# A change to a kernel

A Trainium2 kernel in raw Bass. Each change is traced through the code before it is run; then its result is given, and at the end why.

## The inputs

From the reference program:

~~~python
kernel_name = 'mk_macaron_d2_jaxref_r8_5292e3'
~~~

The reference program's inputs, by name, type and shape:

~~~text
L0_attn_x: float32 [2, 512, 512]
L0_attn_norm_w: float32 [512]
L0_attn_in_proj_w: float32 [18560, 512]
L0_attn_conv_w: float32 [10240, 4]
L0_attn_conv_b: float32 [10240]
L0_attn_dt_bias: float32 [128]
L0_attn_A_log: float32 [128]
L0_attn_Dp: float32 [128]
L0_attn_gnorm_w: float32 [8192]
L0_attn_out_proj_w: float32 [512, 8192]
L0_ffn_w1: int32 [5504, 64]
L0_ffn_s1: float32 [11008]
L0_ffn_w2: int32 [5504, 64]
L0_ffn_s2: float32 [11008]
L0_ffn_w3: int32 [5504, 64]
L0_ffn_s3: float32 [11008]
L1_attn_Wq: float32 [512, 512]
L1_attn_Wk: float32 [128, 512]
L1_attn_Wv: float32 [128, 512]
L1_attn_Wo: float32 [512, 512]
L1_ffn_Wq: float32 [64, 512]
L1_ffn_Wr: float32 [48, 64]
L1_ffn_aux_keys: float32 [128, 64]
L1_ffn_aux_values: float32 [128, 512]
L1_ffn_Wvd: float32 [32, 512]
L1_ffn_Wvu: float32 [512, 32]
L1_ffn_Wu1: float32 [128, 512]
L1_ffn_bu1: float32 [128]
L1_ffn_Wu2: float32 [1, 128]
L1_ffn_bu2: float32 [1]
L1_ffn_gate_w1: float32 []
L1_ffn_gate_bias: float32 []
L1_ffn_log_rel: float32 [128]
~~~

## The kernel

This version passes the check below. Parts that the changes do not touch are left out, as marked.

~~~python
import itertools
import math
from contextlib import ExitStack
import numpy as np
import concourse.bass as bass
from concourse import mybir
from concourse.alu_op_type import AluOpType as ALU
F32 = mybir.dt.float32
F32R = mybir.dt.float32r
I32 = mybir.dt.int32
ACT = mybir.ActivationFunctionType
AX = mybir.AxisListType
P = 128
SEQS, SEQ, D = 2, 512, 512
TOK = SEQS * SEQ
NT = TOK // P
DT = D // P
EPS = 1e-5
HID = 1376
FT = -(-HID // P)
HEADS, HD, GROUPS, STATE, TAPS, CHUNK = 128, 64, 8, 128, 4, 128
INNER = HEADS * HD
# ... lines 23 to 27 left out
BOT, RDIM, NSLOT, VB, UH = 64, 48, 128, 32, 128
class Chip:
    def __init__(self, nc, ctx, prefix):
        self.nc, self.ctx, self.prefix, self.sems = nc, ctx, prefix, []
        ctx.callback(self.leave)
    def leave(self):
        self.nc.clear_and_free_semaphores(self.sems)
        self.nc.all_engine_barrier()
    def sb(self, name, shape, dtype=F32):
        return self.ctx.enter_context(self.nc.sbuf_tensor(self.prefix + name, shape, dtype))
    def pair(self, name, shape):
        return Pair(self.sb(name + "_hi", shape, F32R), self.sb(name + "_lo", shape, F32R))
    def sem(self, name):
        self.sems.append(self.nc.alloc_semaphore(name=self.prefix + name))
        return self.sems[-1]
class Pair:
    def __init__(self, hi, lo):
        self.hi, self.lo, self.hi_read = hi, lo, hi[:].bitcast(F32)
def matmul3(e, out, wh, wl, mh, ml, start, stop):
    e.matmul(out, wh, ml, start=start, stop=False)
    e.matmul(out, wh, mh, start=False, stop=False)
    return e.matmul(out, wl, mh, start=False, stop=stop)
class Chain:
    def __init__(self, eng, sem, base=0):
        self.eng, self.sem, self.base, self.n = eng, sem, base, 0
    def step(self, ins):
        ins.then_inc(self.sem, 1)
        self.n += 1
    def wait(self):
        self.eng.wait_ge(self.sem, self.base + self.n)
    def link(self, ins):
        self.step(ins)
        self.wait()
def norm_transpose(nc, g, name, dst, xn, rms_w=None, var_out=None, sync=None,
                   pool_end=None, act_start=None):
    x, ps, ident, nhalf = g["x"], g["ps"], g["ident"], g["nhalf"]
    with ExitStack() as ctx:
        c = Chip(nc, ctx, name)
        st = c.sb("st", [P, NT, 6])
        mv = c.sb("mv", [P, NT, 2])
        ve = c.sb("ve", [P, NT])
        rstd = c.sb("rstd", [P, NT])
# ... lines 70 to 72 left out
        xr = c.sb("xr", [P, NT, D]) if rms_w is not None else xn
# ... lines 74 to 76 left out
            lo_ready = (c.sem(s) for s in ("var_ready", "rstd_ready", "xn_ready", "ss_ready", "r2_ready",
                                           "xr_ready", "t_done", "t_used", "dve", "v2", "hi_ready", "lo_ready"))
# ... lines 79 to 82 left out
        with nc.Block() as block:
            @block.sync
            def _(e):
                if sync is not None:
                    sync(e)
# ... lines 88 to 166 left out
            def _(e):
                for t in range(NT):
                    e.wait_ge(xr_ready if rms_w is not None else xn_ready, t + 1)
                    if t >= 2:
                        e.wait_ge(t_used, t - 1)
                    for a in range(DT):
                        last = e.transpose(ps[t % 2][:, a * P:(a + 1) * P], xr[:, t, a * P:(a + 1) * P],
# ... lines 174 to 186 stand in the diff
        deq = c.sb("deq", [P, 2, 512])
# ... lines 188 to 198 stand in the diff
        def rows(f):
            return P if f < FT - 1 else FTAIL
        def tile(u):
            return (u % 2, u // 2) if u < 2 * FT else (2, u - 2 * FT)
        def loads(u):
            m, f = tile(u)
# ... lines 205 to 210 stand in the diff
                return t[0:rows(f), :]
            return t[:, 0:DT * rows(f)].rearrange("p (a n) -> p a n", a=DT)
        with nc.Block() as block:
            @block.sync
            def _(e):
                e.dma_start(shifts[:], d["shifts"]).then_inc(sh_in, 16)
                for u in range(NW):
# ... lines 218 to 229 left out
                    else:
                        e.dma_start(rv, d["w2"][f * P:f * P + r, :]).then_inc(raw_in[n], 16)
                        for q in range(r // 32):
                            e.dma_start(sv[32 * q:32 * q + 32], d["s2"][4 * f + q].partition_broadcast(32)
# ... lines 234 to 241 stand in the diff
                    e.wait_ge(raw_in[n], arrived(u))
                    parts = [(view(raw[:, n, :], u), 0)] if m < 2 else \
                        [(raw[0:r, n, :].rearrange("p (n k) -> p n k", k=4)[:, :, k], k + 1) for k in range(4)]
                    for v, k in parts:
                        e.tensor_scalar(v, v, shifts[0:r, k, 0:1], shifts[0:r, k, 1:2],
                                        ALU.logical_shift_left, ALU.arith_shift_right).then_inc(shifted, 1)
                    done[0] += len(parts)
                    e.wait_ge(shifted, done[0])
                    if u >= 2:
# ... lines 251 to 258 stand in the diff
                        dequantize(u)
                    for h in range(2):
                        n = 2 * f + h
                        bank = 4 * (f % 2) + 2 + h
                        e.wait_ge(silued, n + 1)
                        e.wait_ge(b_done, n + 1)
                        e.tensor_tensor(hf[0:r, h, :], ps[bank][0:r, :], sil[0:r, h, :], ALU.mult
                                        ).then_inc(hf_ready, 1)
                        e.wait_ge(hh_hi, n + 1)
                        e.tensor_tensor(hh.lo[0:r, f, h * SEQ:(h + 1) * SEQ], hf[0:r, h, :],
                                        hh.hi_read[0:r, f, h * SEQ:(h + 1) * SEQ], ALU.subtract
                                        ).then_inc(hh_lo, 1)
                for u in range(2 * FT + 4, NW):
                    dequantize(u)
                for t in range(NT):
                    e.wait_ge(o_done, t + 1)
                    e.scalar_tensor_tensor(x[:, t, :], ps[t], 0.5, x[:, t, :], ALU.mult, ALU.add
# ... lines 276 to 281 stand in the diff
                                    view(w.hi_read[:, u % NS, :], u), ALU.subtract).then_inc(w_lo, 1)
            @block.scalar
            def _(e):
                def split(u):
                    e.wait_ge(deq_ready, u + 1)
                    if u >= NS:
# ... lines 288 to 295 stand in the diff
                        n = 2 * f + h
                        e.wait_ge(a_done, n + 1)
                        if f:
                            e.wait_ge(hf_ready, n - 1)
                        e.activation(sil[0:r, h, :], ps[4 * (f % 2) + h][0:r, :], ACT.Silu).then_inc(silued, 1)
                    for h in range(2):
                        n = 2 * f + h
                        e.wait_ge(hf_ready, n + 1)
                        e.copy(hh.hi[0:r, f, h * SEQ:(h + 1) * SEQ], hf[0:r, h, :]).then_inc(hh_hi, 1)
                        split(2 * f + 4 + h)
                for u in range(2 * FT + 4, NW):
# ... lines 307 to 339 stand in the diff
    NH_T = NT // 2
    HT = TOK // 2
# ... lines 342 to 344 left out
    with ExitStack() as ctx:
        c = Chip(nc, ctx, name)
        hT = c.sb("hT", [P, DT, TOK])
        xn = c.sb("xn", [P, NT, D])
        st, mv = c.sb("st", [P, NT, 6]), c.sb("mv", [P, NT, 2])
        ve, rstd, var, vh = (c.sb(n, [P, NT]) for n in ("ve", "rstd", "var", "vh"))
        ra, rb = c.sb("ra", [P, NT]), c.sb("rb", [P, NT])
# ... lines 352 to 360 left out
        rs, rep, at = (c.sb(n, [P, NT, NSLOT]) for n in ("rs", "rep", "at"))
# ... lines 362 to 365 left out
        s1, s2, gate, msk, fac = (c.sb(n, [P, NT]) for n in ("s1", "s2", "gate", "msk", "fac"))
# ... lines 367 to 378 left out
        def half(h):
            return slice(h * NH_T, (h + 1) * NH_T)
# ... lines 381 to 401 left out
            def _(e):
                e.memset(qT[BOT:BOT + 1, :], 1.0).then_inc(row_set, 1)
                e.wait_ge(row_set, 1)
                for h in range(2):
                    e.wait_ge(var_ready, h + 1)
                    e.tensor_tensor(rstd[:, half(h)], ve[:, half(h)], nhalf[:, 0:NH_T], ALU.pow
                                    ).then_inc(rstd_ready, 1)
            @block.tensor
            def _(e):
                def turn(t):
                    e.wait_ge(xn_ready, t + 1)
                    if t >= 2:
                        e.wait_ge(t_used, t - 1)
                    for a in range(DT):
                        last = e.transpose(ps[t % 2][:, a * P:(a + 1) * P], xn[:, t, a * P:(a + 1) * P], ident[:])
                    last.then_inc(t_done, 1)
# ... lines 418 to 503 left out
                def residual(h):
                    for t in range(h * NH_T, (h + 1) * NH_T):
                        e.activation(x[:, t, :], x[:, t, :], ACT.Identity, scale=ra[:, t:t + 1], bias=rb[:, t:t + 1]
                                     ).then_inc(resid, 1)
# ... lines 508 to 640 left out
def attention(nc, g, name):
    x, ps, psum, d, ident = g["x"], g["ps"], g["psum"], g["dram"], g["ident"]
# ... lines 643 to 650 left out
    STEPS = [(b, qt) for qt in reversed(range(QT)) for b in range(SEQS)]
    NS = len(STEPS)
# ... lines 653 to 657 left out
        hT = c.sb("hT", [P, DT, TOK])
# ... lines 659 to 664 left out
        w_in, sel_in, sel_cut, sel_ready, mask_ready = (c.sem(s) for s in (
            "w_in", "sel_in", "sel_cut", "sel_ready", "mask_ready"))
        with ExitStack() as pre:
            xn = pre.enter_context(nc.sbuf_tensor(name + "xn", [P, NT, D], F32))
# ... lines 669 to 760 left out
            def _(e):
                e.memset(neg[:].bitcast(F32), -1.0).then_inc(neg_set, 1)
                e.memset(v[:], 0.0).then_inc(v_set, 1)
                e.wait_ge(v_set, 1)
                e.memset(v[:, :, :, :, ONE], 1.0).then_inc(v_set, 1)
# ... lines 766 to 1032 left out
UNITS = GROUPS * GT
HALF = SEQ // 2
# ... lines 1035 to 1037 left out
        tiles = [("B", 0), ("C", 0), ("h", 0), ("h", 1), ("g", 0)]
# ... lines 1039 to 1058 left out
        self.active = {t: n for n, t in enumerate(order)}
# ... lines 1060 to 1064 left out
def mamba(nc, g, name):
    x, ps, psum, d, ident, ones, nhalf = (g[n] for n in ("x", "ps", "psum", "dram", "ident", "ones", "nhalf"))
    plan = Plan()
    NRAW, NSPLIT = 4, 4
    with ExitStack() as ctx:
        c_ = Chip(nc, ctx, name)
        hT = c_.pair("hT", [P, DT, TOK])
        ts = c_.sb("ts", [P, NT, 2, HEADS])
# ... lines 1073 to 1090 stand in the diff
        cw = c_.sb("cw", [P, GROUPS, 2 + GT, TAPS + 1])
        dgn = c_.sb("dgn", [P, GROUPS, GT, 2])
        hid = c_.sb("hid", [P, 3, SEQS, SEQ])
        bc = c_.sb("bc", [P, 2, SEQS, SEQ])
        gate = c_.sb("gate", [P, 2, SEQS, SEQ])
        z = c_.sb("z", [P, GT, SEQS, SEQ])
        ssq = c_.sb("ssq", [P, SEQS, SEQ])
        zs = c_.pair("zs", [P, 2, SEQ])
        A = c_.sb("A", [P, 2, 2, SEQ])
# ... lines 1100 to 1103 left out
        hcw = c_.sb("hcw", [P, 2 * SEQS, P])
        Eb = c_.sb("Eb", [P, 2, SEQS, HALF])
        yo = c_.sb("yo", [P, SEQS, HALF])
# ... lines 1107 to 1113 stand in the diff
        free = [c_.sem(f"free{i}") for i in range(2)]
        raw_in = [c_.sem(f"raw_in{i}") for i in range(NRAW)]
        A_in = [c_.sem(f"A_in{i}") for i in range(2)]
        E_in = [c_.sem(f"E_in{i}") for i in range(2)]
# ... lines 1118 to 1135 left out
        with nc.Block() as block:
            @block.sync
            def _(e):
# ... lines 1139 to 1142 left out
                def load(k):
                    if k >= len(plan.tiles):
                        return
                    if k >= NRAW:
                        e.wait_ge(s["w_lo"], k - NRAW + 1)
                    src = source(*plan.tiles[k])
                    dst = raw[:, k % NRAW, :]
                    if len(src.shape) == 3:
                        dst = dst.rearrange("p (a n) -> p a n", a=DT)
                    e.dma_start(dst, src).then_inc(raw_in[k % NRAW], 16)
                def load_sums(m):
                    if m >= 2 * UNITS:
                        return
                    if m >= 2:
                        e.wait_ge(s["sub_a"] if m % 2 else s["sub_d"], m // 2)
                        if m % 2:
                            e.wait_ge(s["sub_p"], m // 2)
                    ap = bass.AP(tensor=a_dram.tensor, offset=m // 2 * 2 * TOK + m % 2 * SEQ,
                                 ap=[[0, P], [TOK, 2], [1, SEQ]])
                    e.dma_start(A[:, m % 2], ap).then_inc(A_in[m % 2], 16)
                def load_starts(u):
                    if u >= UNITS:
                        return
                    if u >= 2:
                        e.wait_ge(s["yo_ready"], u - 1)
                    for h in range(2):
# ... lines 1169 to 1188 stand in the diff
                load_sums(3)
                load_sums(4)
                for u in range(UNITS):
# ... lines 1192 to 1203 left out
                        load(plan.tile["B", grp + 1] + 8)
                        load(plan.tile["C", grp + 1] + 8)
# ... lines 1206 to 1209 left out
            def _(e):
# ... lines 1211 to 1245 left out
                def turn(u):
                    begin("t", u)
                    e.wait_ge(s["active"], plan.active["h", u] + 1)
                    out = banks("t", u)
                    for b in range(SEQS):
                        for n in range(4):
                            c, j = divmod(n, 2)
                            last = e.transpose(out[:, c, (2 * b + j) * P:(2 * b + j + 1) * P],
                                               hid[:, u % 3, b, n * P:(n + 1) * P], ident[:])
# ... lines 1255 to 1260 stand in the diff
                            e.wait_ge(s["out_read"], 8 * (u // GT) - 3)
                    for b in range(SEQS):
# ... lines 1263 to 1304 left out
                def out_part(grp, p, i):
# ... lines 1306 to 1311 left out
                    for t in range(4):
                        if i == 0 and p == 1:
                            e.wait_ge(s["out_read"], 8 * grp + t + 1)
                        sl = (slice(None), q % 2, slice(t * P, (t + 1) * P))
# ... lines 1316 to 1324 stand in the diff
                turn_b(0)
                for u in range(UNITS):
# ... lines 1327 to 1355 left out
            def _(e):
# ... lines 1357 to 1362 left out
                def split(k):
                    if k >= len(plan.tiles):
                        return
                    e.wait_ge(raw_in[k % NRAW], 16 * (k // NRAW + 1))
                    e.copy(w.hi[:, k % NSPLIT, :], raw[:, k % NRAW, :]).then_inc(s["w_hi"], 1)
                def newest_tap(kind, n):
                    e.wait_ge(*filled(kind, n))
                    if kind == "h" and n >= 3:
                        e.wait_ge(s["skipped"], n - 2)
                    grp, i = taps(kind, n)
                    e.activation(target(kind, n), banks(kind, n), ACT.Identity, bias=cw[:, grp, i, TAPS:TAPS + 1],
                                 scale=cw[:, grp, i, TAPS - 1:TAPS]).then_inc(s["tapped"], 1)
                    split(plan.tile[kind, n] + 4)
# ... lines 1376 to 1422 left out
                def z_part(grp, p, i):
# ... lines 1424 to 1427 left out
                    e.activation(zs.hi[:, q % 2, :], z[:, i, p, :], ACT.Copy, scale=dgn[:, grp, i, 1:2]
                                 ).then_inc(s["z_hi"], 1)
# ... lines 1430 to 1439 stand in the diff
                gate_silu(0)
                all_differences(1)
                decay(0)
                decay(1)
                turned_b(0)
                for u in range(UNITS):
# ... lines 1446 to 1482 left out
            def _(e):
# ... lines 1484 to 1511 left out
                def gate_product(u):
# ... lines 1513 to 1515 left out
                    e.tensor_tensor(t, t, gate[:, u % 2], ALU.mult).then_inc(s["gated"], 1)
                def add_squares(u):
                    e.wait_ge(s["squared"], u + 1)
                    if u % GT == 0:
                        return
# ... lines 1521 to 1526 stand in the diff
                to_end(0)
                differences(1)
                for u in range(UNITS):
                    grp, i = divmod(u, GT)
                    more = grp + 1 < GROUPS
# ... lines 1532 to 1545 left out
                        low(plan.tile["B", grp + 1] + 4)
                        low(plan.tile["C", grp + 1] + 4)
# ... lines 1548 to 1552 left out
                                e.tensor_tensor(rstd[:], sv[:], nhalf[:, 0:NT], ALU.pow).then_inc(s["rstd_ready"], 1)
            @block.vector
            def _(e):
                ch = Chain(e, s["dve"])
                def convolve(kind, n, which=(1, 2, 3)):
# ... lines 1558 to 1561 left out
                    for k in which:
                        if k > 1:
                            ch.wait()
                        ins = e.scalar_tensor_tensor(t[:, :, k:], banks(kind, n)[:, :, :SEQ - k],
# ... lines 1566 to 1613 left out
                def z_low(grp, p, i):
                    q = part(grp, p, i)
                    e.wait_ge(s["z_hi"], q + 1)
                    e.scalar_tensor_tensor(zs.lo[:, q % 2, :], z[:, i, p, :], dgn[:, grp, i, 1:2],
                                           zs.hi_read[:, q % 2, :], ALU.mult, ALU.subtract).then_inc(s["z_lo"], 1)
                def means(grp):
                    e.wait_ge(*filled("sum", grp))
                    e.tensor_scalar(sv[:], banks("sum", grp)[:, 0, 0:NT], 1.0 / GW, EPS, ALU.mult, ALU.add
                                    ).then_inc(free[pair_of("sum", grp)], 1)
# ... lines 1623 to 1636 stand in the diff
                e.wait_ge(s["const_in"], CONST_IN)
                masked(0, 0)
# ... lines 1639 to 1641 left out
                for u in range(UNITS):
# ... lines 1643 to 1680 left out
                    if more:
                        products(2 * u + 3)
# ... lines 1683 to 1782 stand in the diff
        c = Chip(nc, ctx, "s_")
        g = {"dram": d, "x": c.sb("x", [P, NT, D]), "ident": c.sb("ident", [P, P]), "ones": c.sb("ones", [P, P]),
             "nhalf": c.sb("nhalf", [P, 16]),
             "psum": ctx.enter_context(nc.psum_tensor("psum", [P, 8, 512], F32))}
        g["ps"] = [g["psum"][:, i, :] for i in range(8)]
        loaded, stored, const = c.sem("loaded"), c.sem("stored"), c.sem("const")
        xv = d["x"].rearrange("(t p) n -> p t n", p=P)
        with nc.Block() as block:
            @block.sync
            def _(e):
                e.dma_start(g["x"][:], xv).then_inc(loaded, 16)
                e.dma_start(g["ident"][:], d["ident"]).then_inc(loaded, 16)
                e.wait_ge(loaded, 32)
            @block.gpsimd
            def _(e):
                e.memset(g["ones"][:], 1.0).then_inc(const, 1)
                e.memset(g["nhalf"][:], -0.5).then_inc(const, 1)
                e.wait_ge(const, 2)
        for n, s in enumerate(stages):
            STAGES[s](nc, g, f"{s}{n}_")
        with nc.Block() as block:
            @block.sync
            def _(e):
                e.dma_start(out.rearrange("(t p) n -> p t n", p=P), g["x"][:]).then_inc(stored, 16)
                e.wait_ge(stored, 16)
# ... lines 1808 to 1813 left out
    hi, lo = (0, 4), (28, 28)
# ... lines 1815 to 1837 left out
        for half in range(2):
# ... lines 1839 to 1900 left out
~~~

## The check

Each version is built for the chip and then run in the instruction-level simulator with its race detector on. The run must end, and the outputs must be finite and agree with the reference within bounds. A version can fail by a data race, a semaphore race, a deadlock, NaN or inf, wrong values, a read of memory that it has not written, or a refusal by the build. The simulator fills memory that was never written with NaN and refuses most reads of bytes that still belong to an earlier tile.

## Change 1, to the kernel above

~~~diff
--- before.py
+++ after.py
@@ -174,13 +174,13 @@
                                            ident[:])
                     last.then_inc(t_done, 1)
 def q4_ffn(nc, g, name):
-    x, ps, d = g["x"], g["ps"], g["dram"]
+    x, ps, d, ident, nhalf = g["x"], g["ps"], g["dram"], g["ident"], g["nhalf"]
+    HALF_T = NT // 2
     with ExitStack() as ctx:
         c = Chip(nc, ctx, name)
         hT = c.pair("hT", [P, DT, TOK])
-        with ExitStack() as pre:
-            xn = pre.enter_context(nc.sbuf_tensor(name + "xn", [P, NT, D], F32))
-            norm_transpose(nc, g, name + "n_", hT, xn)
+        st, mv = c.sb("st", [P, NT, 6]), c.sb("mv", [P, NT, 2])
+        ve, rstd = c.sb("ve", [P, NT]), c.sb("rstd", [P, NT])
         NS = 4
         raw = c.sb("raw", [P, 2, 512], I32)
         scl = c.sb("scl", [P, 2, 512])
@@ -188,11 +188,13 @@
         w = c.pair("w", [P, NS, 512])
         shifts = c.sb("shifts", [P, 5, 2], I32)
         hh = c.pair("hh", [P, FT, TOK])
+        xn = c.sb("xn", [P, HALF_T, D])
         hf = c.sb("hf", [P, 2, SEQ])
         sil = c.sb("sil", [P, 2, SEQ])
         sh_in, shifted, deq_ready, w_hi, w_lo, a_done, b_done, silued, hf_ready, hh_hi, hh_lo, w_used, o_done, \
-            x_done = (c.sem(s) for s in ("sh_in", "shifted", "deq_ready", "w_hi", "w_lo", "a_done", "b_done",
-                                         "silued", "hf_ready", "hh_hi", "hh_lo", "w_used", "o_done", "x_done"))
+            x_done, var_ready, rstd_ready, xn_ready, t_done, hT_hi, hT_lo, dve = (c.sem(s) for s in ("sh_in", "shifted", "deq_ready", "w_hi", "w_lo", "a_done", "b_done",
+                                         "silued", "hf_ready", "hh_hi", "hh_lo", "w_used", "o_done", "x_done",
+                                         "var_ready", "rstd_ready", "xn_ready", "t_done", "hT_hi", "hT_lo", "dve"))
         raw_in = [c.sem(f"raw_in{i}") for i in range(2)]
         FTAIL = HID - (FT - 1) * P
         NW = 3 * FT
@@ -205,6 +207,10 @@
             return 4 if m < 2 else 1 + (4 if f < FT - 1 else FTAIL // 32)
         def arrived(u):
             return 16 * sum(loads(v) for v in range(u % 2, u + 1, 2))
+        def half(h):
+            return slice(h * HALF_T, (h + 1) * HALF_T)
+        def turned(t):
+            return 4 + t % 4
         def view(t, u):
             m, f = tile(u)
             if m == 2:
@@ -234,8 +240,29 @@
                                         ).then_inc(raw_in[n], 16)
             @block.vector
             def _(e):
-                e.wait_ge(sh_in, 16)
+                ch = Chain(e, dve)
                 done = [0]
+                def statistics(h):
+                    for t in range(h * HALF_T, (h + 1) * HALF_T):
+                        ch.step(e.bn_stats(st[:, t, :], x[:, t, :]))
+                    ch.wait()
+                    for t in range(h * HALF_T, (h + 1) * HALF_T):
+                        ch.step(e.bn_aggr(mv[:, t, :], st[:, t, :]))
+                    ch.wait()
+                    e.tensor_scalar(ve[:, half(h)], mv[:, half(h), 1], EPS, None, ALU.add).then_inc(var_ready, 1)
+                def normalise(h):
+                    e.wait_ge(rstd_ready, h + 1)
+                    if h:
+                        e.wait_ge(t_done, HALF_T)
+                    for t in range(h * HALF_T, (h + 1) * HALF_T):
+                        e.tensor_scalar(xn[:, t % HALF_T, :], x[:, t, :], mv[:, t, 0:1], rstd[:, t:t + 1],
+                                        ALU.subtract, ALU.mult).then_inc(xn_ready, 1)
+                def low_rows(h):
+                    for t in range(h * HALF_T, (h + 1) * HALF_T):
+                        sl = (slice(None), slice(None), slice(t * P, (t + 1) * P))
+                        e.wait_ge(hT_hi, t + 1)
+                        e.tensor_tensor(hT.lo[sl], ps[turned(t)].rearrange("p (a n) -> p a n", a=DT),
+                                        hT.hi_read[sl], ALU.subtract).then_inc(hT_lo, 1)
                 def dequantize(u):
                     m, f = tile(u)
                     r, n = (P, u % 2) if m < 2 else (rows(f), u % 2)
@@ -251,8 +278,17 @@
                         e.wait_ge(w_lo, u - 1)
                     e.tensor_tensor(view(deq[:, n, :], u), view(raw[:, n, :], u), view(scl[:, n, :], u),
                                     ALU.mult).then_inc(deq_ready, 1)
-                for u in range(4):
-                    dequantize(u)
+                statistics(0)
+                statistics(1)
+                normalise(0)
+                e.wait_ge(sh_in, 16)
+                dequantize(0)
+                low_rows(0)
+                dequantize(1)
+                normalise(1)
+                low_rows(1)
+                dequantize(2)
+                dequantize(3)
                 for f in range(FT):
                     r = rows(f)
                     for u in (2 * f + 4, 2 * f + 5):
@@ -276,6 +312,10 @@
                                            ).then_inc(x_done, 1)
             @block.gpsimd
             def _(e):
+                for h in range(2):
+                    e.wait_ge(var_ready, h + 1)
+                    e.tensor_tensor(rstd[:, half(h)], ve[:, half(h)], nhalf[:, 0:HALF_T], ALU.pow
+                                    ).then_inc(rstd_ready, 1)
                 for u in range(NW):
                     e.wait_ge(w_hi, u + 1)
                     e.tensor_tensor(view(w.lo[:, u % NS, :], u), view(deq[:, u % 2, :], u),
@@ -288,8 +328,17 @@
                         m, f = tile(u - NS)
                         e.wait_ge((a_done, b_done, w_used)[m], 2 * f + 2 if m < 2 else f + 1)
                     e.copy(view(w.hi[:, u % NS, :], u), view(deq[:, u % 2, :], u)).then_inc(w_hi, 1)
-                for u in range(4):
-                    split(u)
+                def high_rows(h):
+                    for t in range(h * HALF_T, (h + 1) * HALF_T):
+                        e.wait_ge(t_done, t + 1)
+                        e.copy(hT.hi[:, :, t * P:(t + 1) * P], ps[turned(t)].rearrange("p (a n) -> p a n", a=DT)
+                               ).then_inc(hT_hi, 1)
+                split(0)
+                high_rows(0)
+                split(1)
+                high_rows(1)
+                split(2)
+                split(3)
                 for f in range(FT):
                     r = rows(f)
                     for h in range(2):
@@ -307,33 +356,52 @@
                     split(u)
             @block.tensor
             def _(e):
-                for f in range(FT):
-                    r = rows(f)
+                def turn(h):
+                    for t in range(h * HALF_T, (h + 1) * HALF_T):
+                        e.wait_ge(xn_ready, t + 1)
+                        if t >= HALF_T:
+                            e.wait_ge(hT_lo, t - HALF_T + 1)
+                        for a in range(DT):
+                            last = e.transpose(ps[turned(t)][:, a * P:(a + 1) * P], xn[:, t % HALF_T, a * P:(a + 1) * P],
+                                               ident[:])
+                        last.then_inc(t_done, 1)
+                def product(f, m, h):
+                    r, u, n = rows(f), 2 * f + m, 2 * f + h
+                    bank = 4 * (f % 2) + 2 * m + h
+                    e.wait_ge(w_lo, u + 1)
+                    wh, wl = view(w.hi[:, u % NS, :], u), view(w.lo[:, u % NS, :], u)
+                    if f >= 2:
+                        e.wait_ge(hf_ready, n - 3)
+                    for a in range(DT):
+                        sl = (slice(None), a, slice(h * SEQ, (h + 1) * SEQ))
+                        last = matmul3(e, ps[bank][0:r, :], wh[:, a, :], wl[:, a, :], hT.hi[sl], hT.lo[sl],
+                                       a == 0, a == DT - 1)
+                    last.then_inc((a_done, b_done)[m], 1)
+                turn(0)
+                e.wait_ge(hT_lo, HALF_T)
+                product(0, 0, 0)
+                turn(1)
+                product(0, 1, 0)
+                e.wait_ge(hT_lo, NT)
+                product(0, 0, 1)
+                product(0, 1, 1)
+                for f in range(1, FT):
                     for m in range(2):
-                        u = 2 * f + m
-                        e.wait_ge(w_lo, u + 1)
-                        wh, wl = view(w.hi[:, u % NS, :], u), view(w.lo[:, u % NS, :], u)
                         for h in range(2):
-                            n = 2 * f + h
-                            bank = 4 * (f % 2) + 2 * m + h
-                            if f >= 2:
-                                e.wait_ge(hf_ready, n - 3)
-                            for a in range(DT):
-                                sl = (slice(None), a, slice(h * SEQ, (h + 1) * SEQ))
-                                last = matmul3(e, ps[bank][0:r, :], wh[:, a, :], wl[:, a, :], hT.hi[sl], hT.lo[sl],
-                                               a == 0, a == DT - 1)
-                            last.then_inc((a_done, b_done)[m], 1)
-                e.wait_ge(hh_lo, 2 * FT)
+                            product(f, m, h)
                 for f in range(FT):
                     r, u = rows(f), 2 * FT + f
                     e.wait_ge(w_lo, u + 1)
-                    for t in range(NT):
+                    for t in (4, 5, 6, 7, 0, 1, 2, 3) if f == 0 else range(NT):
+                        if f == 0 and t in (4, 0):
+                            e.wait_ge(hf_ready, 2 * FT - 2 if t else 2 * FT)
+                        e.wait_ge(hh_lo, 2 * f + t // HALF_T + 1)
                         sl = (slice(0, r), f, slice(t * P, (t + 1) * P))
                         last = matmul3(e, ps[t], hh.hi[sl], hh.lo[sl], w.hi[0:r, u % NS, :], w.lo[0:r, u % NS, :],
                                        f == 0, f == FT - 1)
                         if f == FT - 1:
                             last.then_inc(o_done, 1)
-                        elif t == NT - 1:
+                        elif t == (NT - 1 if f else 3):
                             last.then_inc(w_used, 1)
 def routed_ffn(nc, g, name):
     x, ps, d, ident, ones, nhalf = g["x"], g["ps"], g["dram"], g["ident"], g["ones"], g["nhalf"]
@@ -1073,18 +1141,10 @@
         td = c_.sb("td", [P, SEQS * 2, HEADS])
         a_dram = nc.dram_tensor(name + "a_dram", (HEADS, TOK), F32, kind="Internal").ap()
         e_dram = nc.dram_tensor(name + "e_dram", (HEADS, TOK), F32, kind="Internal").ap()
-        nw = c_.sb("nw", [P, DT])
-        nw_in = c_.sem("nw_in")
-        with nc.Block() as block:
-            @block.sync
-            def _(e):
-                e.dma_start(nw[:], d["norm_w"]).then_inc(nw_in, 16)
-                e.wait_ge(nw_in, 16)
-        with ExitStack() as pre:
-            xn = pre.enter_context(nc.sbuf_tensor(name + "xn", [P, NT, D], F32))
-            norm_transpose(nc, g, name + "n_", hT, xn, rms_w=nw)
-        with ExitStack() as pre:
-            time_steps(nc, g, Chip(nc, pre, name + "t_"), hT, ts, td, a_dram, e_dram)
+        nw, hp, nA = c_.sb("nw", [P, DT]), c_.sb("hp", [P, 2]), c_.sb("nA", [P, 1])
+        st, mv = c_.sb("st", [P, NT, 6]), c_.sb("mv", [P, NT, 2])
+        ve, rs = c_.sb("ve", [P, 2, NT]), c_.sb("rs", [P, 2, NT])
+        ra, rb = c_.sb("ra", [P, NT]), c_.sb("rb", [P, NT])
         raw = c_.sb("raw", [P, NRAW, 512])
         w = c_.pair("w", [P, NSPLIT, 512])
         mask = c_.sb("mask", [P, WCOL])
@@ -1107,7 +1167,16 @@
         prev = c_.sb("prev", [STATE, SEQS, P])
         zero = c_.sb("zero", [P, 1])
         sv, rstd = c_.sb("sv", [P, NT]), c_.sb("rstd", [P, NT])
-        names = ("const_in", "cw_in", "full", "w_hi", "w_lo", "tapped", "active", "hc_ready", "hcw_ready", "sub_d",
+        HALF_T = NT // 2
+        NTC = TOK // HALF
+        xr = z[:, 2:4].rearrange("p a b n -> p (a b) n")
+        zz, az, ez, w1 = (z[:, 4 + n].rearrange("p b n -> p (b n)") for n in range(4))
+        dt, acs, E, dec = zz, ez, az, w1
+        dw = gate[:, 0, 0, :]
+        dws = Pair(zs.hi[:, 0, :], zs.lo[:, 0, :])
+        names = ("nw_in", "dw_in", "dw_hi", "dw_lo", "var_ready", "rs_ready", "xr_ready", "turned", "hT_hi", "hT_lo",
+                 "affine", "resid", "dt_mm", "zz_ready", "az_ready", "ez_ready", "w1_ready", "ln_ready", "a_ready",
+                 "acs_ready", "e_ready", "dif", "dec_ready", "ts_turned", "ts_copied", "stored", "const_in", "cw_in", "full", "w_hi", "w_lo", "tapped", "active", "hc_ready", "hcw_ready", "sub_d",
                  "sub_a", "sub_p", "exped", "m_ready", "state", "prev_ready", "y_done", "o_done", "skipped", "yo_ready",
                  "combined", "gated", "squared", "added", "rstd_ready", "z_hi", "z_lo", "out_used", "out_read", "dve")
         s = {n: c_.sem(n) for n in names}
@@ -1169,20 +1238,29 @@
                         ap = bass.AP(tensor=e_dram.tensor, offset=(2 * u + h) * TOK + HALF,
                                      ap=[[0, HD], [SEQ, SEQS], [1, HALF]])
                         e.dma_start(Eb[HD * h:HD * h + HD, u % 2], ap).then_inc(E_in[u % 2], 16)
+                e.dma_start(dw, d["win"][2 * UNITS + 2 * GROUPS].rearrange("p a n -> p (a n)")
+                            ).then_inc(s["dw_in"], 16)
+                e.dma_start(nw[:], d["norm_w"]).then_inc(s["nw_in"], 16)
+                e.dma_start(hp[:], d["heads"]).then_inc(s["nw_in"], 16)
                 load(0)
                 e.dma_start(cw[:], d["conv"].rearrange("g p a k -> p g a k")).then_inc(s["cw_in"], 16)
                 load(1)
                 load(2)
                 load(3)
-                load_sums(0)
-                load_sums(1)
                 e.dma_start(mask[:, 0:P], d["causal01"]).then_inc(s["const_in"], 16)
                 e.dma_start(mask[:, HALF:], d["causal01"]).then_inc(s["const_in"], 16)
                 e.dma_start(dgn[:], d["dgn"].rearrange("g p a k -> p g a k")).then_inc(s["const_in"], 16)
+                for k in range(4, 8):
+                    load(k)
+                e.wait_ge(s["acs_ready"], NTC)
+                e.dma_start(a_dram, acs).then_inc(s["stored"], 16)
+                e.wait_ge(s["e_ready"], 1)
+                e.dma_start(e_dram, E).then_inc(s["stored"], 16)
+                e.wait_ge(s["stored"], 32)
+                load_sums(0)
+                load_sums(1)
                 load_starts(0)
                 load_starts(1)
-                for k in range(4, 8):
-                    load(k)
                 for item in (("B", 0), ("C", 0), ("h", 0), ("h", 1)):
                     load(plan.tile[item] + 8)
                 load_sums(2)
@@ -1255,6 +1333,8 @@
                     last.then_inc(s["full"], 1)
                 def states(u):
                     e.wait_ge(s["hcw_ready"], u + 1)
+                    if u == 0:
+                        e.wait_ge(s["ts_copied"], 5)
                     if u % GT == 0:
                         e.wait_ge(*freed("bt", u // GT))
                         if u:
@@ -1316,9 +1396,50 @@
                         last = matmul3(e, ps[4 + t], zs.hi[sl], zs.lo[sl], w.hi[:, k % NSPLIT, :],
                                        w.lo[:, k % NSPLIT, :], i == 0, i == GT - 1)
                     last.then_inc(s["out_used"], 1)
+                def turn_rows(h):
+                    for t in range(h * HALF_T, (h + 1) * HALF_T):
+                        e.wait_ge(s["xr_ready"], t + 1)
+                        for a in range(DT):
+                            last = e.transpose(ps[4 - 4 * h + a][:, t % HALF_T * P:(t % HALF_T + 1) * P],
+                                               xr[:, t % HALF_T, a * P:(a + 1) * P], ident[:])
+                        last.then_inc(s["turned"], 1)
+                def time_step(h):
+                    e.wait_ge(s["hT_lo"], DT * (h + 1))
+                    for a in range(DT):
+                        sl = (slice(None), a, slice(h * SEQ, (h + 1) * SEQ))
+                        n = slice(a * HEADS, (a + 1) * HEADS)
+                        last = matmul3(e, ps[4 + h], dws.hi[:, n], dws.lo[:, n], hT.hi[sl], hT.lo[sl], a == 0,
+                                       a == DT - 1)
+                    last.then_inc(s["dt_mm"], 1)
+                def turn_steps():
+                    e.wait_ge(s["zz_ready"], SEQS)
+                    e.wait_ge(s["acs_ready"], NTC)
+                    for n, src in enumerate((dt, acs)):
+                        for t in range(NT):
+                            q = t // 2 % 2 * SEQ + t // 4 * HALF + t % 2 * P
+                            last = e.transpose(ps[(6, 7, 4, 5)[2 * n + t // 4]][:, (t % 4) * P:(t % 4 + 1) * P],
+                                               src[:, q:q + P], ident[:])
+                            if t % 4 == 3:
+                                last.then_inc(s["ts_turned"], 1)
+                def turn_rest():
+                    e.wait_ge(s["dec_ready"], 1)
+                    e.wait_ge(s["ts_copied"], 1)
+                    for t in range(2 * SEQS):
+                        q = t // 2 * SEQ + t % 2 * P
+                        last = e.transpose(ps[6][:, t * P:(t + 1) * P], dec[:, q:q + P], ident[:])
+                    last.then_inc(s["ts_turned"], 1)
+                turn_rows(0)
+                turn_rows(1)
+                e.wait_ge(s["dw_lo"], 1)
+                time_step(0)
+                time_step(1)
                 for item in (("B", 0), ("C", 0), ("h", 0), ("h", 1), ("g", 0)):
                     project(item, 0)
                     project(item, 1)
+                    if item == ("C", 0):
+                        turn_steps()
+                    if item == ("h", 0):
+                        turn_rest()
                 turn(0)
                 inner(0, 0)
                 inner(0, 1)
@@ -1430,10 +1551,43 @@
                 def after_part(grp, p, i):
                     e.wait_ge(s["out_used"], part(grp, p, i) + 1)
                     split(plan.tile["o", grp, p, i] + 4)
-                for k in range(4):
-                    split(k)
+                def high_rows(h):
+                    for a in range(DT):
+                        e.wait_ge(s["turned"], HALF_T * (h + 1))
+                        e.activation(hT.hi[:, a, h * SEQ:(h + 1) * SEQ], ps[4 - 4 * h + a], ACT.Copy,
+                                     scale=nw[:, a:a + 1]).then_inc(s["hT_hi"], 1)
+                def residual(h):
+                    for t in range(h * HALF_T, (h + 1) * HALF_T):
+                        e.activation(x[:, t, :], x[:, t, :], ACT.Identity, scale=ra[:, t:t + 1], bias=rb[:, t:t + 1]
+                                     ).then_inc(s["resid"], 1)
+                e.wait_ge(s["dw_in"], 16)
+                e.copy(dws.hi, dw).then_inc(s["dw_hi"], 1)
+                e.wait_ge(s["nw_in"], 32)
+                e.activation(nA[:], hp[:, 1:2], ACT.Exp).then_inc(s["a_ready"], 1)
+                split(0)
+                split(1)
+                high_rows(0)
+                high_rows(1)
+                split(2)
+                split(3)
+                e.wait_ge(s["affine"], 2)
+                e.wait_ge(s["xr_ready"], NT)
+                residual(0)
+                e.wait_ge(s["zz_ready"], SEQS)
+                e.activation(az, zz, ACT.Abs).then_inc(s["az_ready"], 1)
+                e.wait_ge(s["az_ready"], 1)
+                e.activation(ez, az, ACT.Exp, scale=-1.0).then_inc(s["ez_ready"], 1)
+                e.wait_ge(s["w1_ready"], 1)
+                e.activation(az, w1, ACT.Ln).then_inc(s["ln_ready"], 1)
                 e.wait_ge(s["cw_in"], 16)
-                for item in (("B", 0), ("C", 0), ("h", 0), ("h", 1)):
+                newest_tap("B", 0)
+                residual(1)
+                newest_tap("C", 0)
+                e.wait_ge(s["acs_ready"], NTC)
+                e.activation(E, acs, ACT.Exp).then_inc(s["e_ready"], 1)
+                e.wait_ge(s["dif"], 1)
+                e.activation(dec, dec, ACT.Exp).then_inc(s["dec_ready"], 1)
+                for item in (("h", 0), ("h", 1)):
                     newest_tap(*item)
                 for item in (("B", 0), ("C", 0), ("h", 0)):
                     silu(*item)
@@ -1521,6 +1675,11 @@
                     if u % GT > 1:
                         e.wait_ge(s["added"], adds(u) - 1)
                     e.tensor_tensor(ssq[:], ssq[:], gate[:, u % 2], ALU.add).then_inc(s["added"], 1)
+                for h in range(2):
+                    t = slice(h * HALF_T, (h + 1) * HALF_T)
+                    e.wait_ge(s["var_ready"], h + 1)
+                    e.tensor_tensor(rs[:, :, t], ve[:, :, t], nhalf[:, 0:NT].rearrange("p (a t) -> p a t", a=2),
+                                    ALU.pow).then_inc(s["rs_ready"], 1)
                 e.memset(mask[:, P:HALF], 1.0).then_inc(s["const_in"], 1)
                 for k in range(8):
                     low(k)
@@ -1623,14 +1782,84 @@
                 def outputs(grp, p):
                     e.wait_ge(s["out_used"], part(grp, p, GT - 1) + 1)
                     e.wait_ge(s["rstd_ready"], grp + 1)
+                    e.wait_ge(s["resid"], NT)
                     for t in range(4):
                         n = p * 4 + t
                         e.scalar_tensor_tensor(x[:, n, :], ps[4 + t], rstd[:, n:n + 1], x[:, n, :], ALU.mult, ALU.add
                                                ).then_inc(s["out_read"], 1)
+                def statistics(h):
+                    t4 = range(h * HALF_T, (h + 1) * HALF_T)
+                    cut = slice(h * HALF_T, (h + 1) * HALF_T)
+                    for t in t4:
+                        ch.step(e.bn_stats(st[:, t, :], x[:, t, :]))
+                    ch.wait()
+                    for t in t4:
+                        ch.step(e.bn_aggr(mv[:, t, :], st[:, t, :]))
+                    ch.wait()
+                    ch.step(e.tensor_scalar(ve[:, 0, cut], mv[:, cut, 1], EPS, None, ALU.add))
+                    e.tensor_scalar(ve[:, 1, cut], mv[:, cut, 1], 1.0 + EPS, EPS * EPS, ALU.mult, ALU.add
+                                    ).then_inc(s["var_ready"], 1)
+                    ch.wait()
+                def normalise(h):
+                    e.wait_ge(s["rs_ready"], h + 1)
+                    if h:
+                        e.wait_ge(s["turned"], HALF_T)
+                    for t in range(h * HALF_T, (h + 1) * HALF_T):
+                        e.tensor_scalar(xr[:, t % HALF_T, :], x[:, t, :], mv[:, t, 0:1], rs[:, 1, t:t + 1],
+                                        ALU.subtract, ALU.mult).then_inc(s["xr_ready"], 1)
+                def low_rows(h):
+                    for a in range(DT):
+                        e.wait_ge(s["hT_hi"], DT * h + a + 1)
+                        sl = (slice(None), a, slice(h * SEQ, (h + 1) * SEQ))
+                        e.scalar_tensor_tensor(hT.lo[sl], ps[4 - 4 * h + a], nw[:, a:a + 1], hT.hi_read[sl],
+                                               ALU.mult, ALU.subtract).then_inc(s["hT_lo"], 1)
                 ch.link(e.memset(zero[:], 0.0))
+                statistics(0)
+                statistics(1)
+                normalise(0)
+                e.wait_ge(s["dw_hi"], 1)
+                e.tensor_tensor(dws.lo, dw, dws.hi_read, ALU.subtract).then_inc(s["dw_lo"], 1)
+                e.wait_ge(s["nw_in"], 32)
+                low_rows(0)
+                normalise(1)
+                low_rows(1)
+                e.tensor_scalar(ra[:], rs[:, 0, :], 1.0, None, ALU.add).then_inc(s["affine"], 1)
+                e.scalar_tensor_tensor(rb[:], mv[:, :, 0], -1.0, rs[:, 0, :], ALU.mult, ALU.mult
+                                       ).then_inc(s["affine"], 1)
+                e.wait_ge(s["a_ready"], 1)
+                ch.link(e.tensor_scalar(nA[:], nA[:], -1.0, None, ALU.mult))
+                for h in range(SEQS):
+                    e.wait_ge(s["dt_mm"], h + 1)
+                    e.tensor_scalar(zz[:, h * SEQ:(h + 1) * SEQ], ps[4 + h], hp[:, 0:1], None, ALU.add
+                                    ).then_inc(s["zz_ready"], 1)
+                e.wait_ge(s["ez_ready"], 1)
+                e.tensor_scalar(w1, ez, 1.0, None, ALU.add).then_inc(s["w1_ready"], 1)
+                e.wait_ge(s["w1_ready"], 1)
+                ch.link(e.scalar_tensor_tensor(ez, w1, -1.0, ez, ALU.add, ALU.subtract))
+                ch.link(e.scalar_tensor_tensor(dt, zz, 0.0, ez, ALU.max, ALU.subtract))
+                e.wait_ge(s["ln_ready"], 1)
+                ch.link(e.tensor_tensor(dt, dt, az, ALU.add))
+                ch.link(e.tensor_scalar(w1, dt, nA[:, 0:1], None, ALU.mult))
+                for t in range(NTC):
+                    sl = slice(t * HALF, (t + 1) * HALF)
+                    e.tensor_tensor_scan(acs[:, sl], ones[:, 0:1].to_broadcast([P, HALF]), w1[:, sl], 0.0, ALU.mult,
+                                         ALU.add).then_inc(s["acs_ready"], 1)
+                e.wait_ge(s["acs_ready"], NTC)
+                a3 = acs.rearrange("p (t n) -> p t n", t=NTC)
+                e.tensor_tensor(dec.rearrange("p (t n) -> p t n", t=NTC),
+                                a3[:, :, HALF - 1:HALF].to_broadcast([P, NTC, HALF]), a3, ALU.subtract
+                                ).then_inc(s["dif"], 1)
                 e.wait_ge(s["cw_in"], 16)
+                convolve("B", 0)
+                convolve("C", 0)
+                for n in range(4):
+                    e.wait_ge(s["ts_turned"], n + 1)
+                    src = ps[(6, 7, 4, 5)[n]].rearrange("p (t h) -> p t h", t=4)
+                    e.tensor_copy(ts[:, 4 * (n % 2):4 * (n % 2) + 4, n // 2, :], src).then_inc(s["ts_copied"], 1)
                 differences(0)
-                for item in (("B", 0), ("C", 0), ("h", 0), ("h", 1)):
+                e.wait_ge(s["ts_turned"], 5)
+                e.tensor_copy(td[:], ps[6].rearrange("p (t h) -> p t h", t=4)).then_inc(s["ts_copied"], 1)
+                for item in (("h", 0), ("h", 1)):
                     convolve(*item)
                 differences(2)
                 by_token(0)
@@ -1683,100 +1912,6 @@
                     for i in range(5, GT):
                         z_low(grp, 1, i)
                     outputs(grp, 1)
-def time_steps(nc, g, c_, hT, ts, td, a_dram, e_dram):
-    ps, psum, d, ident = g["ps"], g["psum"], g["dram"], g["ident"]
-    w, ws = c_.sb("w", [P, DT, HEADS]), c_.pair("ws", [P, DT, HEADS])
-    hp = c_.sb("hp", [P, 2])
-    A = c_.sb("A", [P, 1])
-    zz, az, ez, w1 = (c_.sb(n, [P, TOK]) for n in ("zz", "az", "ez", "w1"))
-    dt, acs, dec, E = (c_.sb(n, [P, TOK]) for n in ("dt", "acs", "dec", "E"))
-    one = c_.sb("one", [P, HALF])
-    w_in, mm, zz_ready, az_ready, ez_ready, w1_ready, ln_ready, a_ready, acs_ready, e_ready, dif, dec_ready, turned, \
-        copied, stored, dve, init, w_hi, w_lo = (
-            c_.sem(n) for n in ("w_in", "mm", "zz_ready", "az_ready", "ez_ready", "w1_ready", "ln_ready", "a_ready",
-                                "acs_ready", "e_ready", "dif", "dec_ready", "turned", "copied", "stored", "dve",
-                                "init", "w_hi", "w_lo"))
-    NTC = TOK // HALF
-    with nc.Block() as block:
-        @block.sync
-        def _(e):
-            e.dma_start(w[:], d["win"][-1 + (2 * INNER + 2 * GROUPS * STATE + HEADS) // P]).then_inc(w_in, 16)
-            e.dma_start(hp[:], d["heads"]).then_inc(w_in, 16)
-            e.wait_ge(acs_ready, NTC)
-            e.dma_start(a_dram, acs[:]).then_inc(stored, 16)
-            e.wait_ge(e_ready, 1)
-            e.dma_start(e_dram, E[:]).then_inc(stored, 16)
-            e.wait_ge(stored, 32)
-        @block.tensor
-        def _(e):
-            e.wait_ge(w_lo, 1)
-            for h in range(SEQS):
-                for a in range(DT):
-                    sl = (slice(None), a, slice(h * SEQ, (h + 1) * SEQ))
-                    last = matmul3(e, ps[h], ws.hi[:, a, :], ws.lo[:, a, :], hT.hi[sl], hT.lo[sl], a == 0,
-                                   a == DT - 1)
-                last.then_inc(mm, 1)
-            e.wait_ge(acs_ready, NTC)
-            for n, src in enumerate((dt, acs)):
-                for t in range(NT):
-                    q = t // 2 % 2 * SEQ + t // 4 * HALF + t % 2 * P
-                    last = e.transpose(psum[:, 2 + 2 * n + t // 4, (t % 4) * P:(t % 4 + 1) * P],
-                                       src[:, q:q + P], ident[:])
-                    if t % 4 == 3:
-                        last.then_inc(turned, 1)
-            e.wait_ge(dec_ready, 1)
-            for t in range(2 * SEQS):
-                q = t // 2 * SEQ + t % 2 * P
-                last = e.transpose(psum[:, 6, t * P:(t + 1) * P], dec[:, q:q + P], ident[:])
-            last.then_inc(turned, 1)
-        @block.vector
-        def _(e):
-            ch = Chain(e, dve)
-            e.memset(one[:], 1.0).then_inc(init, 1)
-            e.wait_ge(w_hi, 1)
-            e.tensor_tensor(ws.lo[:], w[:], ws.hi_read, ALU.subtract).then_inc(w_lo, 1)
-            for h in range(SEQS):
-                e.wait_ge(mm, h + 1)
-                e.tensor_scalar(zz[:, h * SEQ:(h + 1) * SEQ], ps[h], hp[:, 0:1], None, ALU.add).then_inc(zz_ready, 1)
-            e.wait_ge(ez_ready, 1)
-            e.tensor_scalar(w1[:], ez[:], 1.0, None, ALU.add).then_inc(w1_ready, 1)
-            e.wait_ge(w1_ready, 1)
-            ch.link(e.scalar_tensor_tensor(ez[:], w1[:], -1.0, ez[:], ALU.add, ALU.subtract))
-            ch.link(e.scalar_tensor_tensor(dt[:], zz[:], 0.0, ez[:], ALU.max, ALU.subtract))
-            e.wait_ge(ln_ready, 1)
-            ch.link(e.tensor_tensor(dt[:], dt[:], az[:], ALU.add))
-            e.wait_ge(a_ready, 1)
-            ch.link(e.tensor_scalar(A[:], A[:], -1.0, None, ALU.mult))
-            ch.link(e.tensor_scalar(w1[:], dt[:], A[:, 0:1], None, ALU.mult))
-            e.wait_ge(init, 1)
-            for t in range(NTC):
-                sl = slice(t * HALF, (t + 1) * HALF)
-                e.tensor_tensor_scan(acs[:, sl], one[:], w1[:, sl], 0.0, ALU.mult, ALU.add).then_inc(acs_ready, 1)
-            e.wait_ge(acs_ready, NTC)
-            a3 = acs[:, :].rearrange("p (t n) -> p t n", t=NTC)
-            e.tensor_tensor(dec[:, :].rearrange("p (t n) -> p t n", t=NTC),
-                            a3[:, :, HALF - 1:HALF].to_broadcast([P, NTC, HALF]), a3, ALU.subtract).then_inc(dif, 1)
-            for n in range(4):
-                e.wait_ge(turned, n + 1)
-                src = ps[2 + n].rearrange("p (t h) -> p t h", t=4)
-                e.tensor_copy(ts[:, 4 * (n % 2):4 * (n % 2) + 4, n // 2, :], src).then_inc(copied, 1)
-            e.wait_ge(turned, 5)
-            e.tensor_copy(td[:], ps[6].rearrange("p (t h) -> p t h", t=4)).then_inc(copied, 1)
-        @block.scalar
-        def _(e):
-            e.wait_ge(w_in, 32)
-            e.copy(ws.hi[:], w[:]).then_inc(w_hi, 1)
-            e.activation(A[:], hp[:, 1:2], ACT.Exp).then_inc(a_ready, 1)
-            e.wait_ge(zz_ready, SEQS)
-            e.activation(az[:], zz[:], ACT.Abs).then_inc(az_ready, 1)
-            e.wait_ge(az_ready, 1)
-            e.activation(ez[:], az[:], ACT.Exp, scale=-1.0).then_inc(ez_ready, 1)
-            e.wait_ge(w1_ready, 1)
-            e.activation(az[:], w1[:], ACT.Ln).then_inc(ln_ready, 1)
-            e.wait_ge(acs_ready, NTC)
-            e.activation(E[:], acs[:], ACT.Exp).then_inc(e_ready, 1)
-            e.wait_ge(dif, 1)
-            e.activation(dec[:], dec[:], ACT.Exp).then_inc(dec_ready, 1)
 def build(nc, d, out, stages):
     ctx = ExitStack()
     with ctx:
~~~

### Trace

1. The hunks, in order.
 - q4_ffn head: `norm_transpose` and its 8-tile `xn` go; `st, mv, ve, rstd`, a 4-tile `xn` and seven semaphores come.
 - q4_ffn helpers: `half`, and `turned(t)` for banks 4 to 7.
 - q4_ffn vector: `statistics`, `normalise`, `low_rows`, interleaved with `dequantize(0..3)`.
 - q4_ffn gpsimd and scalar: the power for `rstd`; `high_rows` among the splits.
 - q4_ffn tensor: `turn`, `product`, new order for f=0, per-half `hh_lo` waits, reordered t for f=0 of the last product.
 - mamba head: `norm_transpose` and `time_steps` go; aliases over `z`, `gate` and `zs` come, with 26 semaphores.
 - mamba queues: sync stores and loads reordered; tensor gets `turn_rows`, `time_step`, `turn_steps`, `turn_rest`; scalar, gpsimd and vector get the matching parts.
 - `time_steps` is deleted.

2. q4_ffn startup. Vector: statistics, `normalise(0)` (waits `rstd_ready` 1), `dequantize(0)`, `low_rows(0)`. Scalar: `split(0)` needs `deq_ready` 1, then `high_rows(0)` needs `t_done` 1..4. Tensor: `turn(0)` needs only `xn_ready` 1..4. Vector then runs `dequantize(1)`, and `normalise(1)` waits `t_done` 4. Tensor meanwhile runs `product(0, 0, 0)`, needing `hT_lo` 4 and `w_lo` 1; gpsimd gives that after `split(0)`. `dequantize(2)` needs `w_lo` 1 and `dequantize(3)` needs 2, met by splits 0 and 1. No cycle.

3. q4_ffn banks. Tiles 0..3 go to banks 4..7; tile 4 reuses bank 4 after `hT_lo` 1, which follows both the scalar and the vector read. Products of f=0 use 0, 2, 1, 3. The first f=1 product, bank 4, comes after `e.wait_ge(hT_lo, NT)`. `xn` slot 0 is rewritten by tile 4 only after `t_done` 4. These close.

4. q4_ffn counters. `a_done` goes to 1 at (0,0,0) and 2 at (0,0,1), so n still matches h. `split(4)` waits `a_done` 2, the last reader of w slot 0. Closed.

5. Does the last product overwrite banks still being read? FT=11, so f=9 uses banks 4..7 and f=10 uses 0..3. At t=4 the wait is `hf_ready` 20, covering n=19; at t=0 it is 22. The hf multiply follows `silued` and `b_done`, so both banks of a pair are read. `hh_lo` for f, t is 2f+1 or 2f+2, the half that is read. `w_used` at f=0 is set after t=3, the last in that order. Closed.

6. q4_ffn space. Visible buffers: x 16 KiB, hT 32, raw/scl/deq 12, w 16, hh 88, xn 8, hf and sil 8, constants about 1: near 181 KiB, below the 208 KiB the Trainium skill's SBUF page gives as usable. Mamba grows by under 1 KiB, and its total cannot be formed.

7. mamba formula. Old: rstd=(v+e)^-½, then an RMS factor of the normalised row. The product is (v(1+e)+e²)^-½, exactly `1.0 + EPS, EPS * EPS`. The residual `x*ra+rb` is x+(x−m)·rstd; the lines of the old one are left out, so the equality rests on form. Weight index: 2·64+16=144, and the old index was 145−1=144.

8. `ve`: `ch.step(e.tensor_scalar(ve[:, 0, cut]...` increments `dve`; the next instruction, on `ve[:, 1, cut]`, increments `var_ready`. Gpsimd reads both rows after only `var_ready` h+1. Is row 0 ordered? The completion of the second vector instruction is what gpsimd sees. The Trainium skill's tensor engine page says ACT and DVE are strict FIFO, and its Vector page says a next op does not start until the pipe empties, though an instruction not held may start earlier and the drain is no visibility fence for a same-engine read. In-order completion of two equal-sized writes on one queue is therefore likely but not stated outright. This stays as a residual risk, for both h.

9. mamba startup. `turn_rows(0)` writes banks 4..7, `turn_rows(1)` 0..3. `high_rows` waits `turned` 4 and 8, and `low_rows` waits `hT_hi`. `time_step(0)` into bank 4 waits `hT_lo` 4; `time_step(1)` into bank 5 waits 8. After 8, all eight banks are read, so projections may use any bank that `zz` does not. The plan's bank numbers are left out; `free` has two entries and `out_part` uses `ps[4 + t]`, consistent with projections on 0..3.

10. Aliases. `dt` over `zz`: Abs has read it, since `ez_ready` follows `az_ready`. `acs` over `ez`: the last reader, the `dt` step, is linked. `E` over `az`: scalar waits `acs_ready` 4, after the linked add. `dec` over `w1`: scalar Ln is covered by `ln_ready`, the scans by `acs_ready` NTC. `dw` in `gate[:, 0]`: vector's read sets `dw_lo`, tensor waits for it, and the gate's values come from later projections. `xr` in z 2..3 ends at `turned` 8; z 4..7 belong to later units, after both stores.

11. mamba deadlock search. Scalar: `residual(0)`, zz chain, `newest_tap("B", 0)`, `residual(1)`, `newest_tap("C", 0)`, then `acs_ready`. Vector reaches `dif` without needing B or C. `split(4)` needs load(4), which waits `w_lo` 1 and stands before sync's `acs_ready` wait. Tensor: B, C, `turn_steps` (acs), then h0, whose pair is freed by vector's `convolve("B", 0)`. `turn_rest` needs `dec_ready` (scalar, after C) and `ts_copied` 1. Vector's `differences(0)` needs the sums, loaded after `stored` 32, which needs `e_ready` from scalar. No cycle.

12. Bank reuse after `turn_steps`: dt goes to 6, 7 and acs to 4, 5, after `zz_ready` 2. `turn_rest` rewrites 6 after `ts_copied` 1. Can `inner(0, 0)` hit bank 6 before the td copy? `turn(0)` first waits for `active` of h0, which needs `convolve("h", 0)`, and vector issues that after the td copy. `states` adds `ts_copied` 5. Closed.

13. Semaphores. `nw_in` and `stored` are waited at their totals, 32. `raw_in[0]` reaches 32 only after `w_lo` 1, hence after `split(0)` has met 16. `x`: `residual` waits `xr_ready` 8, and `outputs` waits `resid` 8. Operands: gpsimd touches only SBUF, and each vector instruction has at most one PSUM tensor input.

14. Weighing: no certain fault was found. The riskiest new access is gpsimd's read of `ve[:, 0]`, covered by the later FIFO vector instruction that sets `var_ready`; the aliases over `z` are closed by `acs_ready` and `stored`. Next come the omitted bank plan and mamba's space. A pass is forecast, with a data race as the main alternative.

Verdict before the run: it passes the check (chance of passing: 71 in 100).

### Result

The version failed with a data race.

~~~text
RaceCondition: Single-core race (core 0)
READ(mamba1_ts) without proper synchronization with prior op WRITE(mamba1_ts) which is DVE instruction #247, but this READ is only synchronized with DVE instructions through #243.
Prior Instruction I-15889 : DVE TensorCopy wait:S[mamba1_ts_turned]>=3 out=[dt.float32@mamba1_ts_set+128:[[2048, 128], [256, 4], [1, 128]]] in=[dt.float32@psum_set+2048:[[4096, 128], [1, 512]]]  update:S[mamba1_ts_copied]++1
Current Instruction I-15893 : DVE TensorScalarPtr wait:S[mamba1_A_in0]>=16 out=[dt.float32@mamba1_L_set:[[4608, 128], [1, 256]]] in=[dt.float32@mamba1_A_set:[[2048, 128], [1, 256]], dt.float32@mamba1_ts_set+128:[[2048, 128], [1, 1]], dt.float32@mamba1_zero_set:[[1, 128], [0, 256]]] op0=AluOpType.subtract reverse0=False op1=AluOpType.min reverse1=False apply_transpose=False is_tensor_scalar_addr=False is_scalar_tensor_tensor=True is_tensor_tensor_scan=False negate_second_output=False 
~~~

## Trying a fix

The message names two DVE instructions: #247 (I-15889), the `tensor_copy` waiting `ts_turned` 3, reads PSUM at 2048, bank 4, and writes `ts` from offset 128, the `acs` column. The reader, I-15893, writes `L` after `A_in0` 16, so it is `differences(0)`. The change moved the copies beside it. `A_in` follows the stores of `acs` and `E`, not the copies; nothing waits for `ts_copied`, and queue order does not protect the read. The #243 is likely `convolve("C", 0)`'s last chain wait. The repair must order each engine's first `ts` read after the copies: a wait for 4 before `differences(0)`, since `td` comes fifth. `to_end(0)`, `differences(1)` and `all_differences(1)` likely read these tables too, with no printed wait, so 5 is waited there.

~~~diff
--- before.py
+++ after.py
@@ -1593,4 +1593,5 @@
                     silu(*item)
                 gate_silu(0)
+                e.wait_ge(s["ts_copied"], 5)
                 all_differences(1)
                 decay(0)
@@ -1684,4 +1685,5 @@
                 for k in range(8):
                     low(k)
+                e.wait_ge(s["ts_copied"], 5)
                 to_end(0)
                 differences(1)
@@ -1857,4 +1859,5 @@
                     src = ps[(6, 7, 4, 5)[n]].rearrange("p (t h) -> p t h", t=4)
                     e.tensor_copy(ts[:, 4 * (n % 2):4 * (n % 2) + 4, n // 2, :], src).then_inc(s["ts_copied"], 1)
+                e.wait_ge(s["ts_copied"], 4)
                 differences(0)
                 e.wait_ge(s["ts_turned"], 5)
~~~

The wait for 4 counts exactly the four `ts` copies, already issued by the same queue. Count 5 needs only `ts_turned` 5, `dec_ready` and the sums, all produced ahead of the new scalar and gpsimd waits, so no cycle appears. Later vector reads of `ts` follow the wait for 4. No space or increment is added. What remains is a second fault in the left-out bank plan or alias users that this early race hid. Chance of passing: 80 in 100.

The patched version passed the check.

The run confirms that the message is gone and no second fault shows in the simulator; it was not run on a chip. The wait for 4 cures the reported pair. The scalar and gpsimd waits rest on left-out lines and were not tested alone. The cause's "nothing waits for `ts_copied`" is false: tensor has `e.wait_ge(s["ts_copied"], 1)` and one for 5. Nor does count 5 need "only" the forecast's three things: `convolve("B", 0)` and `convolve("C", 0)` also precede it.

## Why change 1 failed

The rule that decides the case is the race detector's: a vector read of a vector write needs a wait that covers the write, an explicit drain or a barrier such as `all_engine_barrier` between them, and queue order alone does not count.

Before the change, the copies ran inside `time_steps`; the end of its `Chip` ran `all_engine_barrier` before any reader. The change deleted that boundary.

The chip is unclear. The Trainium skill's Vector page reports stale scalar operands between consecutive vector instructions and says that one intervening instruction removed this; the n=3 copy stands between here. The check is stricter than that measurement, although the page also says that AWS's compiler asks for a semaphore.

The trace in hindsight. No step visited the `ts` read on vector. Step 11 names `differences(0)` only for deadlock, and step 12 follows `ts_copied` as protection of bank 6 and in the wait of `states`. Neither asked whether the copies had completed before a later instruction on the vector queue read `ts`.

The printed lines showed four `ts_copied` increments followed at once by `differences(0)`, while `ts_copied` was waited only on tensor, at 1 and 5. The removed `time_steps` scope showed the lost barrier. That `differences` reads `ts` lies in left-out lines, but `ts` is built for later readers.

Step 8 had the Vector page's warning in hand and applied it only to `ve[:, 0]`. Those `ve` lines are unchanged in the patched version and the check did not object; the chip is not settled by that. Step 14 then called that `ve` read the riskiest new access and did not list the `ts` read.

To carry over. When a change merges a separately scoped block into the main one, list every tile that block produced and find a completion wait before each later reader, including readers on the producing Vector engine itself.
